# A change to a kernel

A Trainium2 kernel in raw Bass. Each change is traced through the code before it is run; then its result is given, and at the end why.

## The inputs

From the reference program:

~~~python
kernel_name = 'mk_adaln_d1_jaxref_r4_26d60f'
~~~

The reference program's inputs, by name, type and shape:

~~~text
L0_attn_X: float32 [2, 1024, 512]
L0_attn_W_in: float32 [512, 1536]
L0_attn_b_in: float32 [1536]
L0_attn_W_out: float32 [512, 512]
L0_attn_b_out: float32 [512]
L0_attn_gamma: float32 [512]
L0_attn_beta: float32 [512]
L0_ffn_gate_w: float32 [512, 8]
L0_ffn_w_gate: float32 [8, 512, 352]
L0_ffn_w_up: float32 [8, 512, 352]
L0_ffn_w_down: float32 [8, 352, 512]
L0_ffn_sw_gate: float32 [512, 704]
L0_ffn_sw_up: float32 [512, 704]
L0_ffn_sw_down: float32 [704, 512]
L0_c: float32 [2, 512]
L0_wmod: float32 [512, 3072]
~~~

## The kernel

This version passes the check below. Parts that the changes do not touch are left out, as marked.

~~~python
import numpy as np
import concourse.bass as bass
from concourse import mybir
from contextlib import ExitStack
F32, F32R, I32 = mybir.dt.float32, mybir.dt.float32r, mybir.dt.int32
ALU, ACT, AX = mybir.AluOpType, mybir.ActivationFunctionType, mybir.AxisListType
P = 128
B, S, D = 2, 1024, 512
T = B * S
NT = T // P
GT = 4
GN = GT * P
NG = T // GN
DC = D // P
ROT = D // 2
EPS = 1e-5
E, H, HS = 8, 352, 704
SM = [min(P, HS - P * m) for m in range(-(-HS // P))]
RM = [min(P, H - P * m) for m in range(-(-H // P))]
NS, NR = len(SM), len(RM)
# ... lines 21 to 23 left out
COLS = ROUNDS * E * CT
TCOLS = COLS + CT
# ... lines 26 to 36 stand in the diff
    def dram(name, shape, dt=F32):
        return nc.dram_tensor(name, shape, dt, kind="Internal").ap()
    mod_d = dram("mod_d", [B, 6 * D])
    base_d = dram("base_d", [T, D])
# ... lines 41 to 44 left out
    with ctx:
        ctx.enter_context(nc.allow_non_contiguous_dma(reason="vectors of a few hundred values"))
        def sem(name):
            return ctx.enter_context(nc.semaphore(name))
        def region(stack):
            return lambda name, shape, dt=F32: stack.enter_context(nc.sbuf_tensor(name, shape, dt))
        sb = region(ctx)
        with ExitStack() as r_phase:
            al = region(r_phase)
# ... lines 54 to 59 stand in the diff
            wkv = al("wkv", [P, 2, 2, DC, D], F32R)
            cos = al("cos", [P, S])
            sin = al("sin", [P, S])
            sq = al("sq", [P, 2, GN])
# ... lines 64 to 67 left out
        bc_c = sb("bc_c", [P, B, D])
        bc_ga = sb("bc_ga", [P, B, D])
        bc_gb = sb("bc_gb", [P, B, D])
        bout, mabs = bc_gb[:, 0, :], bc_gb[0:B, 1, :]
        ident = sb("ident", [P, P])
# ... lines 73 to 76 left out
        scT = sb("scT", [P, DC, B])
        gb_col = sb("gb_col", [P, 2, DC])
        b_col = sb("b_col", [P, 3, DC])
# ... lines 80 to 82 left out
        mv = sb("mv", [P, GT, 2])
        ve = sb("ve", [P, GT])
        rs = sb("rs", [P, GT])
# ... lines 86 to 88 left out
        gw = sb("gw", [P, DC, E])
# ... lines 90 to 92 left out
        gi = sb("gi", [P, 2, CT], I32)
        si = sb("si", [P, 2, CT], I32)
        wc = sb("wc", [P, 2, 2, CT])
# ... lines 96 to 102 stand in the diff
                atmp = al1("atmp", [P, 2, GN])
                kv = al1("kv", [P, 5, GN])
                rk = al1("rk", [P, 2, GN])
                rv = al1("rv", [P, 2, GN])
                mrow = al1("mrow", [B, D])
            qa = al("qa", [P, 2, DC, GN], F32R)
            tmp = al("tmp", [P, DC, GN])
            stage = al("stage", [P, 2, 2 * D])
            rows = al("rows", [P, GT, D])
            hx = al("hx", [P, GT, D])
        with ExitStack() as s_phase:
            al = region(s_phase)
# ... lines 115 to 142 left out
            ewst = al("ewst", [P, 2, NR * D])
            tab = al("tab", [P, TCOLS, 2], I32)
# ... lines 145 to 168 stand in the diff
        w_mm, a_done, a_ready = sem("w_mm"), sem("a_done"), sem("a_ready")
        q_mm, qa_hi, qa_lo, y_mm = sem("q_mm"), sem("qa_hi"), sem("qa_lo"), sem("y_mm")
        base_in = [sem(f"base_in{j}") for j in range(GT)]
        x2_ready, h2_half, h2_ready = sem("x2_ready"), sem("h2_half"), sem("h2_ready")
        x2_out = [sem(f"x2_out{j}") for j in range(GT)]
        h2_out = [sem(f"h2_out{j}") for j in range(GT)]
        t2_mm, t2_hi, t2_lo, lg_mm = sem("t2_mm"), sem("t2_hi"), sem("t2_lo"), sem("lg_mm")
# ... lines 176 to 180 left out
        s_gu_mm, s_silu, s_mul, s_hi, s_lo = sem("s_gu_mm"), sem("s_silu"), sem("s_mul"), sem("s_hi"), sem("s_lo")
# ... lines 182 to 186 left out
        idx_ready, picked_in = sem("idx_ready"), sem("picked_in")
        wc_ready, gs_ready, gsel_ready = sem("wc_ready"), sem("gs_ready"), sem("gsel_ready")
        rt_mm, rt_hi, rt_lo = sem("rt_mm"), sem("rt_hi"), sem("rt_lo")
        gu_mm, r_silu, r_mul, r_hi, r_lo = sem("gu_mm"), sem("r_silu"), sem("r_mul"), sem("r_hi"), sem("r_lo")
        down_mm, y_ready, y_out, added = sem("down_mm"), sem("y_ready"), sem("y_out"), sem("added")
# ... lines 192 to 205 stand in the diff
                return [(sd[0:SM[m], part, m, :], src[0:SM[m], (m % 2) * D:(m % 2 + 1) * D]) for m in (2 * h, 2 * h + 1)]
            ks = slice(2 * h, 2 * h + 2)
# ... lines 208 to 210 left out
            dst = wq[:, part, ks, :] if w == "Q" else wkv[:, part, w == "V", ks, :]
            return [(dst[:, :, 0:ROT].rearrange("p k (two f) -> p k two f", two=2),
                     src[:, :, 0:ROT].rearrange("p k (f two) -> p k two f", two=2)),
                    (dst[:, :, ROT:D], src[:, :, ROT:D])]
        block = ctx.enter_context(nc.Block())
# ... lines 216 to 229 stand in the diff
                    sp.dma_start(dst[:, 0:HS], src).then_inc(piece_in[n % 2], 16)
                    return
                if w == "sdown":
                    at = 2 * h * P
                    dst = dst.rearrange("p (k n) -> p k n", k=2)
# ... lines 235 to 241 left out
                dst = dst.rearrange("p (k n) -> p k n", k=2)
                if w == "O" and h == 0:
                    src = W_out[0:ROT, :].rearrange("(p k) n -> p k n", k=2)
                elif w == "O":
                    src = W_out[half, :].rearrange("(k p) n -> p k n", k=2)
# ... lines 247 to 323 stand in the diff
                sp.dma_start(rows[:, j, :], tile_rows(base_d, t)).then_inc(base_in[j], 16)
            for t in range(GT):
# ... lines 326 to 328 left out
            for g in range(NG):
# ... lines 330 to 335 left out
                for j in range(GT):
# ... lines 337 to 339 left out
                    sp.wait_ge(h2_ready, t + 1)
                    sp.dma_start(tile_rows(h2_d, t), hx[:, j, :]).then_inc(h2_out[j], 16)
# ... lines 342 to 347 stand in the diff
                if t >= 2:
                    sp.wait_ge(s_out[t % 2], 16 * (t // 2))
                sp.wait_ge(x2_out[t % GT], 16 * (t // GT + 1))
                sp.dma_start(xrow[:, t % 2, :], tile_rows(x2_d, t)).then_inc(x2_in[t % 2], 16)
# ... lines 352 to 356 left out
            def load_expert(w, par, pieces=range(3)):
                e = w % E if isinstance(w, int) else sp.snap(w % E)
                before = None if isinstance(w, int) else [sp.snap(3 * w + q - 1) for q in range(3)]
                for q in pieces:
                    slot = (par + q) % 2
# ... lines 362 to 365 left out
                    if q < 2:
                        src = (w_gate, w_up)[q][bass.ds(e, 1), :, :].rearrange("e (k p) n -> p (e k) n", p=P)
                        dst = ewst[:, slot, 0:DC * H].rearrange("p (k n) -> p k n", k=DC)
                        sp.dma_start(dst, src).then_inc(ew_in[q], 16)
                    else:
                        full = H // P
                        dst = ewst[:, slot, 0:full * D].rearrange("p (k n) -> p k n", k=full)
# ... lines 373 to 396 left out
        def _(pool):
            steps = [0]
            def link(ins):
                steps[0] += 1
                ins.then_inc(pool_step, 1)
                pool.wait_ge(pool_step, steps[0])
# ... lines 403 to 410 left out
            pool.affine_select(out=upper[:, :], in_=ones[:, :], compare_op=ALU.is_gt, fill=0.0,
                               base=0, pattern=[[1, P]], channel_multiplier=-1).then_inc(consts, 1)
# ... lines 413 to 443 stand in the diff
                link(pool.tensor_tensor(kv[:, 3, :], kv[:, 3, :], cos[:, at], ALU.mult))
                link(pool.tensor_tensor(kv[:, 3, :], kv[:, 2, :], kv[:, 3, :], ALU.add))
                pool.tensor_tensor(kv[:, 2, :], rv[:, 0, :], rv[:, 1, :], ALU.subtract).then_inc(v_turned, 1)
            def token_weights(g):
                pool.wait_ge(nrm_ready, g + 1)
                if g:
# ... lines 450 to 465 stand in the diff
                norm_power(2 * NG + g)
                for j in range(GT):
                    pool.wait_ge(h2_half, GT * g + j + 1)
                    pool.tensor_tensor(hx[:, j, :], hx[:, j, :], bc_s[:, g // 2, :], ALU.add).then_inc(h2_ready, 1)
# ... lines 470 to 517 left out
        def _(act):
            def split_hi(n):
                w, h = PIECES[n]
                arrived(act, n)
                for dst, src in split_views(n, 0):
                    last = nc.scalar.activation(dst, src, ACT.Copy)
                last.then_inc(hi_done, 1)
# ... lines 525 to 535 left out
            def copy_kv(g, n):
                i, m = KV_ORDER[n]
                N = 8 * g + n
                act.wait_ge(kv_mm, N + 1)
                if n < 4 and g:
                    act.wait_ge(a_done, DC * g)
                if n >= 4:
                    act.wait_ge(prod, DC * g + (1, 2, 2, 3)[n - 4])
                bias = b_col[:, i, m:m + 1]
                src = bank[KV_BANKS[n % 4]][:, :]
                nc.scalar.activation(kv[:, KV_SLOT[n], :], src, ACT.Identity, bias=bias).then_inc(kv_copied, 1)
                if N >= 2:
                    act.wait_ge(sq_mm, N - 1)
                nc.scalar.activation(sq[:, n % 2, :], src, ACT.Square, bias=bias).then_inc(sq_ready, 1)
            act.wait_ge(c_in, 16 * B)
# ... lines 551 to 568 stand in the diff
                for m in range(DC):
                    act.wait_ge(q_mm, DC * g + m + 1)
                    if g == 0:
                        act.wait_ge(t_lo, NT)
                        act.wait_ge(a_done, NT)
                    else:
                        act.wait_ge(y_mm, GT * g)
                        act.wait_ge(lg_mm, g)
                        act.wait_ge(t2_lo, DC * g)
                    src = bank[Q_BANKS[(DC * g + m) % 3]][:, :]
                    col = dict(bias=a_col[:, b, 1, m:m + 1], scale=a_col[:, b, 0, m:m + 1])
                    nc.scalar.activation(tmp[:, m, :], src, ACT.Identity, **col)
                    nc.scalar.activation(qa[:, 0, m, :], src, ACT.Identity, **col).then_inc(qa_hi, 1)
            def transposed2(g):
                for k in range(DC):
                    n = DC * g + k
                    act.wait_ge(t2_mm, n + 1)
                    src = bank[T2_BANKS[k % 2]][:, :]
                    if k == 0:
                        act.wait_ge(qa_lo, DC * (g + 1))
                    nc.scalar.activation(tmp[:, k, :], src, ACT.Copy)
                    nc.scalar.activation(xt[:, g, 0, k, :], src, ACT.Copy).then_inc(t2_hi, 1)
# ... lines 591 to 604 left out
            def shared(g):
                for m in range(NS):
                    s_silu_of(g, m)
                    if m:
                        s_hi_of(g, m - 1)
                    if g == 0 and m >= 3:
                        split_hi(25 + m)
                s_hi_of(g, NS - 1)
# ... lines 613 to 656 left out
            act.wait_ge(a_done, NT)
            act.wait_ge(sq_mm, 8 * NG)
            scaled_q(0)
# ... lines 660 to 670 stand in the diff
            shared(2)
# ... lines 672 to 695 left out
        def _(dve):
            steps = [0]
            def link(ins):
                steps[0] += 1
                ins.then_inc(dve_step, 1)
                dve.wait_ge(dve_step, steps[0])
            def split_lo(n):
                i = SPLITS.index(PIECES[n])
                arrived(dve, n)
                dve.wait_ge(hi_done, i + 1)
                his = split_views(n, 0)
                for (dst, src), (hi, _) in zip(split_views(n, 1), his):
                    last = dve.tensor_tensor(dst, src, hi.bitcast(F32), ALU.subtract)
# ... lines 709 to 715 stand in the diff
                    dve.wait_ge(mod_out, 16 * i)
                if w in ("sa", "sb"):
                    dve.tensor_copy(row, src).then_inc(mod_row, 1)
                elif w in ("ca", "cb"):
                    dve.tensor_scalar_add(row, src, 1.0).then_inc(mod_row, 1)
                else:
                    link(dve.tensor_copy(row, src))
                    link(dve.scalar_tensor_tensor(mabs, row, -1.0, row, ALU.mult, ALU.max))
                    dve.tensor_scalar(row, row, 0.0, 2.0, ALU.is_ge, ALU.mult)
# ... lines 725 to 731 stand in the diff
                for j in range(GT):
# ... lines 733 to 751 stand in the diff
                for j in range(GT):
                    last = dve.tensor_tensor(hx[:, j, :], hx[:, j, :], bc_c[:, b, :], ALU.mult)
                link(last)
# ... lines 755 to 765 stand in the diff
                    dve.tensor_tensor(xt[:, g, 1, k, :], atmp[:, k % 2, :], xt[:, g, 0, k, :].bitcast(F32),
                                      ALU.subtract).then_inc(t_lo, 1)
# ... lines 768 to 783 left out
            def sum_products(g):
                dve.wait_ge(w_mm, g + 1)
                dve.wait_ge(prod, DC * (g + 1))
                for m in range(DC):
                    weighted = kv[:, (0, 1, 2, 4)[m], :]
                    dve.tensor_tensor_reduce(out=weighted, in0=weighted,
                                             in1=bank[W_BANK][:, :], scale=1.0, scalar=0.0, op0=ALU.mult,
                                             op1=ALU.add, accum_out=a_part[:, g, m:m + 1]).then_inc(a_done, 1)
            def finish_a(b):
                n = NG // B
                dve.wait_ge(a_done, DC * n * (b + 1))
# ... lines 795 to 810 stand in the diff
                    finish_a(0)
# ... lines 812 to 815 left out
                    second_norm(g + 1)
# ... lines 817 to 859 stand in the diff
                dve.wait_ge(s_silu, n + 1)
                dve.tensor_tensor(gbuf[n % 3][0:r, :], gbuf[n % 3][0:r, :], bank[UP_BANKS[m % 2]][0:r, :], ALU.mult)\
                    .then_inc(s_mul, 1)
# ... lines 863 to 868 left out
            def shared(g):
                for m in range(NS):
                    s_mul_of(g, m)
                    if m:
                        s_lo_of(g, m - 1)
                    if g == 0 and m >= 3:
                        split_lo(25 + m)
                s_lo_of(g, NS - 1)
# ... lines 877 to 953 left out
            def expert_lo(w, par, q):
# ... lines 955 to 961 left out
                for r, a, z, at in parts:
                    last = dve.tensor_tensor(ew[par][0:r, 1, a:z], ewst[0:r, slot, at:at + z - a],
# ... lines 964 to 999 left out
            dve.wait_ge(bc_in, 16 * 5)
# ... lines 1001 to 1015 stand in the diff
            top_two()
            shared(1)
# ... lines 1018 to 1050 left out
        def _(pe):
            def product3(dst, a, b, first, last):
                nc.tensor.matmul(dst, a[0], b[0], start=first, stop=False)
                nc.tensor.matmul(dst, a[0], b[1], start=False, stop=False)
                return nc.tensor.matmul(dst, a[1], b[0], start=False, stop=last)
            def mod_matmul(i):
                w = MODS[i]
# ... lines 1058 to 1069 stand in the diff
                pe.wait_ge(xn_ready, GT * (g + 1))
                for k in range(DC):
                    n = DC * g + k
                    if n >= 2:
# ... lines 1074 to 1089 stand in the diff
                last.then_inc(kv_mm, 1)
            def square_sums(g, n):
# ... lines 1092 to 1097 left out
                                            ones[:, 0:1], start=n == 0 and j == 0, stop=n == 7 and j == GT - 1,
                                            skip_group_check=True)
# ... lines 1100 to 1106 stand in the diff
                    last = nc.tensor.matmul(bank[W_BANK][:, j * P:(j + 1) * P], wtok[:, j:j + 1].to_broadcast([P, P]),
                                            ident[:, :], start=True, stop=True)
                last.then_inc(w_mm, 1)
            def q_matmul(g, chunks=range(DC)):
                for m in chunks:
                    n = DC * g + m
                    if n >= 3:
                        pe.wait_ge(qa_hi, n - 2)
                    for k in range(DC):
                        last = product3(bank[Q_BANKS[n % 3]][:, :], [wq[:, s, k, m * P:(m + 1) * P] for s in range(2)],
                                        [xt[:, g, s, k, :] for s in range(2)], k == 0, k == DC - 1)
# ... lines 1118 to 1126 stand in the diff
                    kv_matmul(g, n)
                    if n == 0 and g:
# ... lines 1129 to 1148 stand in the diff
                    if n >= 2:
                        pe.wait_ge(s_mul, n - 1)
                    for i, to in enumerate((GATE_BANKS, UP_BANKS)):
                        for k in range(DC):
                            last = product3(bank[to[m % 2]][0:r, :], [sgu[:, s, i, k, m * P:m * P + r] for s in range(2)],
                                            [xt[:, g, s, k, :] for s in range(2)], k == 0, k == DC - 1)
                    last.then_inc(s_gu_mm, 1)
# ... lines 1156 to 1181 left out
            def expert_gate_up(u, par):
                for c in range(2 * NR):
# ... lines 1184 to 1189 left out
                    for i, to in enumerate((GATE_BANKS, UP_BANKS)):
                        for k in range(DC):
                            col = (i * DC + k) * H + m * P
# ... lines 1193 to 1195 left out
            def expert_down(u, par):
                pe.wait_ge(ew_lo, 3 * u + 3)
                for j in range(CT):
# ... lines 1199 to 1203 left out
                    for m in range(NR):
                        r, col = RM[m], 2 * DC * H + m * D
                        last = product3(bank[DOWN_BANKS[(par + j) % 2]][:, :],
# ... lines 1207 to 1228 stand in the diff
                    if n >= 2:
                        pe.wait_ge(t2_hi, n - 1)
                    for j in range(GT):
# ... lines 1232 to 1237 stand in the diff
                    for k in range(DC):
# ... lines 1239 to 1246 stand in the diff
                    if g == NG - 1:
                        pe.wait_ge(t2_lo, NT)
# ... lines 1249 to 1291 left out
~~~

## The check

Each version is built for the chip and then run in the instruction-level simulator with its race detector on. The run must end, and the outputs must be finite and agree with the reference within bounds. A version can fail by a data race, a semaphore race, a deadlock, NaN or inf, wrong values, a read of memory that it has not written, or a refusal by the build. The simulator fills memory that was never written with NaN and refuses most reads of bytes that still belong to an earlier tile.

## Change 1, to the kernel above

~~~diff
--- before.py
+++ after.py
@@ -26,11 +26,12 @@
 HALF = CAP // 2
 EW = 2 * DC * H + NR * D
 MOD = ["sa", "ca", "ga", "sb", "cb", "gb"]
-WEIGHTS = ["sa", "ca", "K", "V", "ga", "sb", "cb", "Q", "O", "gb"]
+WEIGHTS = ["sa", "ca", "K", "V", "ga", "sb", "cb", "gb", "Q", "O"]
 PIECES = [(w, h) for w in WEIGHTS for h in range(2)]
 PIECES += [(w, k) for k in range(DC) for w in ("sgate", "sup")]
 PIECES += [("sdown", k) for k in range(NS // 2)]
 MODS = [w for w in WEIGHTS if w in MOD]
+EARLY = 8
 SPLITS = [p for p in PIECES if p[0] not in MOD]
 def build(nc, X, W_in, b_in, W_out, b_out, gamma, beta, gate_w, w_gate, w_up, w_down,
           sw_gate, sw_up, sw_down, c, wmod, cos_t, sin_t, out):
@@ -54,6 +55,10 @@
             ew0 = al("ew0", [P, 2, EW], F32R)
             ht0 = al("ht0", [P, 2, DC, CAP], F32R)
             picked = al("picked", [P, CT, D])
+        with ExitStack() as start:
+            al = region(start)
+            al("xt_head", [P, NG // 2, 2 * DC * GN])
+            early = al("early", [P, EARLY, 2 * D])
         xt = sb("xt", [P, NG, 2, DC, GN], F32R)
         with ExitStack() as a1_phase:
             al = region(a1_phase)
@@ -96,7 +101,13 @@
         begin = sb("begin", [P, 5])
         with ExitStack() as a_phase:
             al = region(a_phase)
+            with ExitStack() as a1_phase:
+                rows1 = region(a1_phase)("rows1", [P, GT, D])
             wq = al("wq", [P, 2, DC, D], F32R)
+            with ExitStack() as a1_phase:
+                al1 = region(a1_phase)
+                xn = al1("xn", [P, GT, D])
+                hb = al1("hb", [P, 2, D])
             wo = al("wo", [P, 2, DC, D], F32R)
             with ExitStack() as a1_phase:
                 al1 = region(a1_phase)
@@ -145,24 +156,26 @@
             w01 = al("w01", [P, 2, TCOLS])
             gidx = al("gidx", [P, TCOLS], I32)
         gbuf = [a[:, 0, :] for a in (bc_s, bc_c, bc_ga)]
-        modrow = [mrow[:, :]] * 5 + [sq[0:B, 0, :]]
+        a1_rows = (rows, rows1)
+        ygate = bc_gb
         bank = [ctx.enter_context(nc.psum_tensor(f"bank{i}", [P, GN], F32)) for i in range(8)]
         T_BANKS, KV_BANKS, NORM_BANK, W_BANK = (0, 1), (2, 3, 4, 5), 6, 7
         GATE_BANKS, UP_BANKS, DOWN_BANKS, RT_BANKS = (2, 4), (3, 5), (6, 7), (0, 1)
         Q_BANKS, Y_BANKS, T2_BANKS, LG_BANK = (2, 3, 4), (6, 7), (0, 5), 1
         consts = sem("consts")
-        small_in = sem("small_in")
+        small_in, bias_in, table_in = sem("small_in"), sem("bias_in"), sem("table_in")
         c_in = sem("c_in")
         sc_ready = sem("sc_ready")
+        early_in = [sem(f"early_in{i}") for i in range(EARLY)]
         piece_in = [sem(f"piece_in{i}") for i in range(2)]
         mod_mm, mod_row, mod_out, bc_in = sem("mod_mm"), sem("mod_row"), sem("mod_out"), sem("bc_in")
         bout_in = sem("bout_in")
         hi_done, lo_done = sem("hi_done"), sem("lo_done")
-        x_in = [sem(f"x_in{j}") for j in range(GT)]
+        x_in = [sem(f"x_in{j}") for j in range(2 * GT)]
         dve_step, pool_step, act_step = sem("dve_step"), sem("pool_step"), sem("act_step")
         ve_ready, rs_ready = sem("ve_ready"), sem("rs_ready")
         h_ready, h_read, base_ready = sem("h_ready"), sem("h_read"), sem("base_ready")
-        base_out = [sem(f"base_out{j}") for j in range(GT)]
+        base_out = [sem(f"base_out{j}") for j in range(2 * GT)]
         xn_ready, t_mm, t_hi, t_lo = sem("xn_ready"), sem("t_mm"), sem("t_hi"), sem("t_lo")
         kv_mm, kv_copied, sq_ready, sq_mm = sem("kv_mm"), sem("kv_copied"), sem("sq_ready"), sem("sq_mm")
         v_turned, prod, nrm_ready, w_ready = sem("v_turned"), sem("prod"), sem("nrm_ready"), sem("w_ready")
@@ -192,14 +205,19 @@
         ew, ht = (ew0, ew1), (ht0, ht1)
         EW_PART = [(0, DC * H), (DC * H, 2 * DC * H), (2 * DC * H, EW)]
         def arrived(eng, n):
-            eng.wait_ge(piece_in[n % 2], 16 * (n // 2 + 1 + (n == len(PIECES) - 1)))
+            if n < EARLY:
+                return eng.wait_ge(early_in[n], 16)
+            n -= EARLY
+            eng.wait_ge(piece_in[n % 2], 16 * (n // 2 + 1 + (n == len(PIECES) - EARLY - 1)))
+        def piece_slot(n):
+            return early[:, n, :] if n < EARLY else stage[:, n % 2, :]
         def tile_rows(ap, t):
             return ap[t * P:(t + 1) * P, :]
         KV_ORDER = [(0, 0), (0, 1), (1, 0), (1, 1), (0, 2), (1, 2), (0, 3), (1, 3)]
         KV_SLOT = [0, 1, 2, 3, 2, 3, 4, 3]
         def split_views(n, part):
             w, h = PIECES[n]
-            src = stage[:, n % 2, :]
+            src = piece_slot(n)
             if w in ("sgate", "sup"):
                 return [(sgu[:, part, w == "sup", h, :], src[:, 0:HS])]
             if w == "sdown":
@@ -216,14 +234,15 @@
         @block.sync
         def _(sp):
             def load_piece(n):
-                if n >= 2:
+                if n >= EARLY + 2:
                     w, h = PIECES[n - 2]
                     if w in MOD:
                         sp.wait_ge(mod_mm, 2 * MODS.index(w) + h + 1)
                     else:
                         sp.wait_ge(lo_done, SPLITS.index(PIECES[n - 2]) + 1)
                 w, h = PIECES[n]
-                dst = stage[:, n % 2, :]
+                dst = piece_slot(n)
+                arrives = early_in[n] if n < EARLY else piece_in[n % 2]
                 half = slice(2 * h * P, 2 * (h + 1) * P)
                 if w in ("sgate", "sup"):
                     src = (sw_gate if w == "sgate" else sw_up)[h * P:(h + 1) * P, :]
@@ -247,77 +266,87 @@
                 else:
                     col = D * ("Q", "K", "V").index(w) if w in "QKV" else D * MOD.index(w)
                     src = (W_in if w in "QKV" else wmod)[half, col:col + D].rearrange("(k p) n -> p k n", k=2)
-                sp.dma_start(dst, src).then_inc(piece_in[n % 2], 16)
+                sp.dma_start(dst, src).then_inc(arrives, 16)
             def load_x(t):
-                if t >= GT:
-                    sp.wait_ge(base_out[t % GT], 16 * (t // GT))
-                sp.dma_start(rows[:, t % GT, :], tile_rows(X, t)).then_inc(x_in[t % GT], 16)
+                slot, g = t % (2 * GT), t // GT
+                if g >= 2:
+                    sp.wait_ge(base_out[slot], 16 * (g // 2))
+                sp.dma_start(a1_rows[g % 2][:, t % GT, :], tile_rows(X, t)).then_inc(x_in[slot], 16)
             def store_base(t):
+                slot, g = t % (2 * GT), t // GT
                 sp.wait_ge(base_ready, t + 1)
-                sp.dma_start(tile_rows(base_d, t), rows[:, t % GT, :]).then_inc(base_out[t % GT], 16)
+                sp.dma_start(tile_rows(base_d, t), a1_rows[g % 2][:, t % GT, :]).then_inc(base_out[slot], 16)
             def store_mod(i):
                 col = D * MOD.index(MODS[i])
                 sp.wait_ge(mod_row, i + 1)
-                sp.dma_start(mod_d[:, col:col + D], modrow[i]).then_inc(mod_out, 16)
+                sp.dma_start(mod_d[:, col:col + D], mrow[:, :]).then_inc(mod_out, 16)
             def spread_mod(i):
                 w = MODS[i]
                 col = D * MOD.index(w)
                 sp.wait_ge(mod_out, 16 * (i + 1))
                 dst = {"sa": bc_s, "ca": bc_c, "ga": bc_ga, "sb": bc_s, "cb": bc_c, "gb": bc_gb}[w]
-                if w in ("sb", "cb", "gb"):
+                if w in ("sb", "cb"):
                     sp.wait_ge(h_ready, NT)
+                if w == "gb":
                     sp.wait_ge(h_read, NT)
+                    sp.wait_ge(x2_ready, NT)
                 sp.dma_start(dst[:, :, :], mod_d[:, col:col + D].partition_broadcast(P)).then_inc(bc_in, 16)
             for b in range(B):
                 sp.dma_start(cT[:, :, b], c[b, :].rearrange("(k p) -> p k", p=P)).then_inc(c_in, 16)
-            for n in range(2):
+            for n in range(4):
                 load_piece(n)
             for t in range(GT):
                 load_x(t)
-            for n in range(2, 4):
+            for n in range(4, EARLY):
                 load_piece(n)
             sp.dma_start(gb_col[:, 0, :], gamma.rearrange("(k p) -> p k", p=P)).then_inc(small_in, 16)
             sp.dma_start(gb_col[:, 1, :], beta.rearrange("(k p) -> p k", p=P)).then_inc(small_in, 16)
-            for i, part in enumerate((1, 2, 0)):
-                seg = b_in[part * D:(part + 1) * D]
-                sp.dma_start(b_col[:, i, 0:2], seg[0:ROT].rearrange("(p k) -> p k", k=2)).then_inc(small_in, 16)
-                sp.dma_start(b_col[:, i, 2:4], seg[ROT:D].rearrange("(k p) -> p k", p=P)).then_inc(small_in, 16)
-            sp.dma_start(gw[:, :, :], gate_w.rearrange("(k p) e -> p k e", p=P)).then_inc(small_in, 16)
-            sp.dma_start(cos[:, :], cos_t).then_inc(small_in, 16)
-            sp.dma_start(sin[:, :], sin_t).then_inc(small_in, 16)
-            sp.dma_start(bout, b_out.partition_broadcast(P)).then_inc(bout_in, 16)
             for i in range(2):
                 store_mod(i)
                 spread_mod(i)
-            for n in range(4, 10):
-                load_piece(n)
+            load_piece(8)
+            load_piece(9)
+            sp.dma_start(bout, b_out.partition_broadcast(P)).then_inc(bout_in, 16)
+            for i, part in enumerate((1, 2, 0)):
+                seg = b_in[part * D:(part + 1) * D]
+                sp.dma_start(b_col[:, i, 0:2], seg[0:ROT].rearrange("(p k) -> p k", k=2)).then_inc(bias_in, 16)
+                sp.dma_start(b_col[:, i, 2:4], seg[ROT:D].rearrange("(k p) -> p k", p=P)).then_inc(bias_in, 16)
+            for t in range(GT, 2 * GT):
+                load_x(t)
+            sp.dma_start(cos[:, :], cos_t).then_inc(table_in, 16)
+            sp.dma_start(sin[:, :], sin_t).then_inc(table_in, 16)
+            sp.dma_start(gw[:, :, :], gate_w.rearrange("(k p) e -> p k e", p=P)).then_inc(table_in, 16)
             store_mod(2)
             spread_mod(2)
             load_piece(10)
             load_piece(11)
-            for t in range(2 * GT):
+            for t in range(GT):
                 store_base(t)
-                load_x(GT + t)
+                load_x(2 * GT + t)
             store_mod(3)
             load_piece(12)
             load_piece(13)
+            for t in range(GT, 2 * GT):
+                store_base(t)
+                load_x(2 * GT + t)
+            store_mod(4)
+            load_piece(14)
+            load_piece(15)
             for t in range(2 * GT, 3 * GT):
                 store_base(t)
-                load_x(GT + t)
-            store_mod(4)
-            for n in range(14, 18):
-                load_piece(n)
+            store_mod(5)
+            load_piece(16)
+            load_piece(17)
             for t in range(3 * GT, NT):
                 store_base(t)
             spread_mod(3)
             spread_mod(4)
             load_piece(18)
             load_piece(19)
-            store_mod(5)
-            spread_mod(5)
             def load_base(t):
                 j = t % GT
-                sp.wait_ge(base_out[j], 16 * NG)
+                for slot in (j, GT + j):
+                    sp.wait_ge(base_out[slot], 16 * NG // 2)
                 if t >= GT:
                     sp.wait_ge(x2_out[j], 16 * (t // GT))
                     sp.wait_ge(h2_half, t - GT + 1)
@@ -342,6 +371,7 @@
                 if g == 0:
                     sp.dma_start(out[T:T + CAP, :], X[0:CAP, :]).then_inc(pad_in, 16)
             load_piece(30)
+            spread_mod(5)
             sp.wait_ge(tab_ready, 1)
             sp.dma_start(slot_d.rearrange("(p c) two -> p c two", p=P), tab[:, 0:COLS, :]).then_inc(slot0_out, 16)
             def load_x2(t):
@@ -413,31 +443,30 @@
             def norm_power(n):
                 pool.wait_ge(ve_ready, n + 1)
                 pool.tensor_tensor(rs[:, :], ve[:, :], nhalf[:, 0:GT], ALU.pow).then_inc(rs_ready, 1)
-            def base_rows(g):
-                b = g // (NG // B)
-                def add_bias(j):
-                    pool.wait_ge(h_ready, GT * g + j + 1)
-                    pool.tensor_tensor(rv[:, j % 2, :], hx[:, j, :], bout, ALU.add).then_inc(h_read, 1)
-                def finish(j):
-                    pool.wait_ge(h_read, GT * g + j + 1)
-                    link(pool.tensor_tensor(rv[:, j % 2, :], rv[:, j % 2, :], bc_ga[:, b, :], ALU.mult))
-                    pool.tensor_tensor(rows[:, j, :], rows[:, j, :], rv[:, j % 2, :], ALU.add)\
-                        .then_inc(base_ready, 1)
-                add_bias(0)
-                add_bias(1)
+            def add_bias(g, j):
+                pool.wait_ge(h_ready, GT * g + j + 1)
+                if GT * g + j >= 2:
+                    pool.wait_ge(base_ready, GT * g + j - 1)
+                pool.tensor_tensor(hb[:, j % 2, :], hx[:, j, :], bout, ALU.add).then_inc(h_read, 1)
+            def finish_base(g, j):
+                row = a1_rows[g % 2][:, j, :]
+                pool.wait_ge(h_read, GT * g + j + 1)
+                link(pool.tensor_tensor(hb[:, j % 2, :], hb[:, j % 2, :], bc_ga[:, g // (NG // B), :], ALU.mult))
+                pool.tensor_tensor(row, row, hb[:, j % 2, :], ALU.add).then_inc(base_ready, 1)
+            def base_start(g):
+                add_bias(g, 0)
+                add_bias(g, 1)
                 norm_power(2 * g + 1)
-                finish(0)
-                pool.wait_ge(base_ready, GT * g + 1)
-                add_bias(2)
-                finish(1)
-                pool.wait_ge(base_ready, GT * g + 2)
-                add_bias(3)
-                finish(2)
-                finish(3)
+            def base_rest(g):
+                finish_base(g, 0)
+                add_bias(g, 2)
+                finish_base(g, 1)
+                add_bias(g, 3)
+                finish_base(g, 2)
+                finish_base(g, 3)
             def turn_v(g):
                 at = slice((g * GN) % S, (g * GN) % S + GN)
                 pool.wait_ge(kv_copied, 8 * g + 4)
-                pool.wait_ge(base_ready, min(GT * (g + 2), NT))
                 pool.tensor_tensor(rv[:, 0, :], kv[:, 2, :], cos[:, at], ALU.mult)
                 link(pool.tensor_tensor(rv[:, 1, :], kv[:, 3, :], sin[:, at], ALU.mult))
                 pool.tensor_tensor(kv[:, 2, :], kv[:, 2, :], sin[:, at], ALU.mult)
@@ -450,16 +479,19 @@
                     pool.wait_ge(w_mm, g)
                 link(pool.tensor_tensor(rnm[:, :, :], nrm[:, :, :], nhalf[:, :].rearrange("p (t k) -> p t k", k=2), ALU.pow))
                 pool.tensor_tensor(wtok[:, :], rnm[:, :, 0], rnm[:, :, 1], ALU.mult).then_inc(w_ready, 1)
+            norm_power(0)
             pool.wait_ge(bout_in, 16)
-            pool.wait_ge(small_in, 16 * 11)
-            norm_power(0)
+            base_start(0)
             pool.wait_ge(bc_in, 16 * 3)
-            base_rows(0)
+            base_rest(0)
+            pool.wait_ge(table_in, 16 * 3)
             for g in range(NG):
                 if g + 1 < NG:
                     norm_power(2 * g + 2)
-                    base_rows(g + 1)
+                    base_start(g + 1)
                 turn_v(g)
+                if g + 1 < NG:
+                    base_rest(g + 1)
                 token_weights(g)
             pool.wait_ge(bc_in, 16 * 5)
             for g in range(NG):
@@ -551,18 +583,20 @@
             nc.scalar.activation(scT[:, :, :], cT[:, :, :], ACT.Silu).then_inc(sc_ready, 1)
             for n in range(4, 8):
                 split_hi(n)
-            act.wait_ge(small_in, 16 * 11)
+            act.wait_ge(small_in, 16 * 2)
             transposed(0)
+            act.wait_ge(bias_in, 16 * 6)
             for g in range(NG):
-                for n in range(6):
+                for n in range(7):
                     copy_kv(g, n)
                 if g + 1 < NG:
                     transposed(g + 1)
-                copy_kv(g, 6)
+                else:
+                    split_hi(16)
+                    split_hi(17)
                 copy_kv(g, 7)
-                if g == 1:
-                    for n in range(14, 18):
-                        split_hi(n)
+            split_hi(18)
+            split_hi(19)
             def scaled_q(g):
                 b = g // 2
                 act.wait_ge(a_ready, b + 1)
@@ -660,11 +694,12 @@
             for g in range(NG):
                 for n in range(20 + 2 * g, 22 + 2 * g):
                     split_hi(n)
-                if g == NG - 1:
-                    shared(0)
-                transposed2(g)
+                if g:
+                    transposed2(g - 1)
                 if g + 1 < NG:
                     scaled_q(g + 1)
+            shared(0)
+            transposed2(NG - 1)
             act.wait_ge(lg_ready, 1)
             nc.scalar.activation(sc[:, :, :], sc[:, :, :], ACT.Exp).then_inc(exp_ready, 1)
             shared(1)
@@ -709,7 +744,7 @@
                 last.then_inc(lo_done, 1)
             def mod_vector(i):
                 w = MODS[i]
-                row = modrow[i]
+                row = mrow[:, :]
                 src = bank[W_BANK][0:B, :]
                 dve.wait_ge(mod_mm, 2 * i + 2)
                 if i:
@@ -725,7 +760,7 @@
                     link(dve.tensor_scalar_max(mabs, mabs, 0.25))
                     dve.scalar_tensor_tensor(row, row, -1.0, mabs, ALU.add, ALU.mult)\
                         .then_inc(mod_row, 1)
-            def variance(n, src):
+            def statistics(src):
                 for j in range(GT):
                     last = dve.bn_stats(st6[:, j, :], src[:, j, :])
                 link(last)
@@ -733,19 +768,20 @@
                     last = dve.bn_aggr(mv[:, j, :], st6[:, j, :])
                 link(last)
                 dve.tensor_scalar_add(ve[:, :], mv[:, :, 1], EPS).then_inc(ve_ready, 1)
-                dve.wait_ge(rs_ready, n + 1)
-            def norm_rows(j, src):
-                return dve.tensor_scalar(hx[:, j, :], src[:, j, :], mv[:, j, 0:1], rs[:, j:j + 1],
+            def norm_rows(j, dst, src):
+                return dve.tensor_scalar(dst[:, j, :], src[:, j, :], mv[:, j, 0:1], rs[:, j:j + 1],
                                          ALU.subtract, ALU.mult)
+            def x_statistics(g):
+                for j in range(GT):
+                    dve.wait_ge(x_in[g % 2 * GT + j], 16 * (g // 2 + 1))
+                statistics(a1_rows[g % 2])
             def first_norm(g):
                 b = g // (NG // B)
-                for j in range(GT):
-                    dve.wait_ge(x_in[j], 16 * (g + 1))
-                variance(2 * g, rows)
+                dve.wait_ge(rs_ready, 2 * g + 1)
                 if g:
-                    dve.wait_ge(t_mm, DC * g)
-                for j in range(GT):
-                    last = norm_rows(j, rows)
+                    dve.wait_ge(h_read, GT * g)
+                for j in range(GT):
+                    last = norm_rows(j, hx, a1_rows[g % 2])
                 link(last)
                 if g == 0:
                     dve.wait_ge(bc_in, 16 * 2)
@@ -755,11 +791,13 @@
                 for j in range(GT):
                     dve.tensor_tensor(hx[:, j, :], hx[:, j, :], bc_s[:, b, :], ALU.add).then_inc(h_ready, 1)
                 dve.wait_ge(h_ready, GT * (g + 1))
-                variance(2 * g + 1, hx)
+                statistics(hx)
             def second_norm(g):
-                for j in range(GT):
-                    dve.wait_ge(h_read, GT * g + j + 1)
-                    norm_rows(j, hx).then_inc(xn_ready, 1)
+                dve.wait_ge(rs_ready, 2 * g + 2)
+                if g:
+                    dve.wait_ge(t_mm, DC * g)
+                for j in range(GT):
+                    norm_rows(j, xn, hx).then_inc(xn_ready, 1)
             def transposed_lo(g):
                 for k in range(DC):
                     dve.wait_ge(t_hi, DC * g + k + 1)
@@ -795,16 +833,19 @@
                 link(dve.tensor_tensor(a_col[:, b, 0, :], a_part[:, n * b, :], a_part[:, n * b + 1, :], ALU.add))
                 link(dve.tensor_scalar(a_col[:, b, 0, :], a_col[:, b, 0, :], 0.5, 0.5, ALU.mult, ALU.add))
                 dve.tensor_tensor(a_col[:, b, 1, :], a_col[:, b, 0, :], b_col[:, 2, :], ALU.mult).then_inc(a_ready, 1)
+            x_statistics(0)
             mod_vector(0)
             mod_vector(1)
             for n in range(4, 8):
                 split_lo(n)
-            mod_vector(2)
-            dve.wait_ge(small_in, 16 * 11)
             first_norm(0)
             second_norm(0)
             transposed_lo(0)
+            mod_vector(2)
+            dve.wait_ge(table_in, 16 * 3)
             for g in range(NG):
+                if g + 1 < NG:
+                    x_statistics(g + 1)
                 if g:
                     sum_products(g - 1)
                 if g == 2:
@@ -817,43 +858,53 @@
                 product(g, 2)
                 if g + 1 < NG:
                     transposed_lo(g + 1)
+                else:
+                    split_lo(16)
+                    split_lo(17)
                 product(g, 3)
                 dve.wait_ge(sq_mm, 8 * (g + 1))
                 if g:
                     dve.wait_ge(w_ready, g)
                 dve.tensor_copy(nrm[:, :, :], bank[NORM_BANK][:, 0:2 * GT].rearrange("p (t k) -> p t k", k=2))\
                     .then_inc(nrm_ready, 1)
-                if g < 2:
+                if g < 3:
                     mod_vector(3 + g)
-                if g == 1:
-                    for n in range(14, 18):
-                        split_lo(n)
             sum_products(NG - 1)
             finish_a(1)
-            mod_vector(5)
+            split_lo(18)
+            split_lo(19)
             def qa_lo_parts(g):
                 for m in range(DC):
                     dve.wait_ge(qa_hi, DC * g + m + 1)
                     dve.tensor_tensor(qa[:, 1, m, :], tmp[:, m, :], qa[:, 0, m, :].bitcast(F32), ALU.subtract)\
                         .then_inc(qa_lo, 1)
-            def residual_norm(g):
-                b = g // (NG // B)
+            def residual(g):
                 for j in range(GT):
                     t = GT * g + j
                     dve.wait_ge(y_mm, t + 1)
-                    if g:
-                        dve.wait_ge(t2_mm, DC * g)
+                    link(dve.tensor_tensor(ygate[:, j % 2, :], bank[Y_BANKS[t % 2]][:, :], bc_ga[:, g // (NG // B), :],
+                                           ALU.mult))
+                    dve.wait_ge(base_in[j], 16 * (g + 1))
+                    dve.tensor_tensor(rows[:, j, :], rows[:, j, :], ygate[:, j % 2, :], ALU.add).then_inc(x2_ready, 1)
+                dve.wait_ge(x2_ready, GT * (g + 1))
+                statistics(rows)
+            def ffn_norm(g):
+                dve.wait_ge(rs_ready, 2 * NG + g + 1)
+                if g:
+                    dve.wait_ge(t2_mm, DC * g)
+                    for j in range(GT):
                         dve.wait_ge(h2_out[j], 16 * g)
-                    link(dve.tensor_tensor(hx[:, j, :], bank[Y_BANKS[t % 2]][:, :], bc_ga[:, b, :], ALU.mult))
-                    dve.wait_ge(base_in[j], 16 * (g + 1))
-                    dve.tensor_tensor(rows[:, j, :], rows[:, j, :], hx[:, j, :], ALU.add).then_inc(x2_ready, 1)
-                dve.wait_ge(x2_ready, GT * (g + 1))
-                variance(2 * NG + g, rows)
-                for j in range(GT):
-                    last = norm_rows(j, rows)
+                for j in range(GT):
+                    last = norm_rows(j, hx, rows)
                 link(last)
                 for j in range(GT):
-                    dve.tensor_tensor(hx[:, j, :], hx[:, j, :], bc_c[:, b, :], ALU.mult).then_inc(h2_half, 1)
+                    dve.tensor_tensor(hx[:, j, :], hx[:, j, :], bc_c[:, g // (NG // B), :], ALU.mult)\
+                        .then_inc(h2_half, 1)
+            def transposed2_lo(g):
+                for k in range(DC):
+                    dve.wait_ge(t2_hi, DC * g + k + 1)
+                    dve.tensor_tensor(xt[:, g, 1, k, :], tmp[:, k, :], xt[:, g, 0, k, :].bitcast(F32),
+                                      ALU.subtract).then_inc(t2_lo, 1)
             def s_mul_of(g, m):
                 n = NS * g + m
                 r = SM[m]
@@ -1001,15 +1052,14 @@
             for g in range(NG):
                 for n in range(20 + 2 * g, 22 + 2 * g):
                     split_lo(n)
-                residual_norm(g)
-                if g == NG - 1:
-                    shared(0)
-                for k in range(DC):
-                    dve.wait_ge(t2_hi, DC * g + k + 1)
-                    dve.tensor_tensor(xt[:, g, 1, k, :], tmp[:, k, :], xt[:, g, 0, k, :].bitcast(F32),
-                                      ALU.subtract).then_inc(t2_lo, 1)
+                residual(g)
+                if g:
+                    transposed2_lo(g - 1)
+                ffn_norm(g)
                 if g + 1 < NG:
                     qa_lo_parts(g + 1)
+            shared(0)
+            transposed2_lo(NG - 1)
             gate_scores()
             dve.wait_ge(bc_in, 16 * 6)
             shared_rows(0)
@@ -1058,12 +1108,12 @@
                 if i:
                     pe.wait_ge(mod_row, i)
                 if i > 3:
-                    pe.wait_ge(a_done, DC if i == 4 else NT)
+                    pe.wait_ge(a_done, DC * (i - 3))
                 for h in range(2):
                     n = PIECES.index((w, h))
                     arrived(pe, n)
                     for k in range(2):
-                        last = nc.tensor.matmul(bank[W_BANK][0:B, :], scT[:, 2 * h + k, :], stage[:, n % 2, k * D:(k + 1) * D],
+                        last = nc.tensor.matmul(bank[W_BANK][0:B, :], scT[:, 2 * h + k, :], piece_slot(n)[:, k * D:(k + 1) * D],
                                                 start=h + k == 0, stop=h + k == 2)
                     last.then_inc(mod_mm, 1)
             def transposes(g):
@@ -1074,16 +1124,16 @@
                         pe.wait_ge(t_hi, n - 1)
                     for j in range(GT):
                         last = nc.tensor.transpose(bank[T_BANKS[k % 2]][:, j * P:(j + 1) * P],
-                                                   hx[:, j, k * P:(k + 1) * P], ident[:, :])
+                                                   xn[:, j, k * P:(k + 1) * P], ident[:, :])
                     last.then_inc(t_mm, 1)
             def kv_matmul(g, n):
                 i, m = KV_ORDER[n]
                 N = 8 * g + n
-                if n == 0:
-                    pe.wait_ge(t_lo, DC * (g + 1))
                 if N >= 4:
                     pe.wait_ge(sq_ready, N - 3)
                 for k in range(DC):
+                    if n == 0:
+                        pe.wait_ge(t_lo, DC * g + k + 1)
                     last = product3(bank[KV_BANKS[n % 4]][:, :],
                                     [wkv[:, s, i, k, m * P:(m + 1) * P] for s in range(2)],
                                     [xt[:, g, s, k, :] for s in range(2)], k == 0, k == DC - 1)
@@ -1100,7 +1150,7 @@
                 last.then_inc(sq_mm, 1)
             def spread_weights(g):
                 pe.wait_ge(w_ready, g + 1)
-                pe.wait_ge(mod_row, min(4 + g, 5))
+                pe.wait_ge(mod_row, min(4 + g, 6))
                 if g:
                     pe.wait_ge(a_done, DC * g)
                 for j in range(GT):
@@ -1118,9 +1168,10 @@
                     last.then_inc(q_mm, 1)
             pe.wait_ge(consts, 4)
             pe.wait_ge(sc_ready, 1)
-            for i in range(3):
-                mod_matmul(i)
+            mod_matmul(0)
+            mod_matmul(1)
             transposes(0)
+            mod_matmul(2)
             pe.wait_ge(lo_done, 4)
             for g in range(NG):
                 for n in range(8):
@@ -1129,20 +1180,18 @@
                         spread_weights(g - 1)
                     if n:
                         square_sums(g, n - 1)
-                    if n == 5 and g + 1 < NG:
+                    if n == 7 and g + 1 < NG:
                         transposes(g + 1)
-                if g == 0:
-                    mod_matmul(3)
-                if g == 1:
-                    mod_matmul(4)
+                if g < 3:
+                    mod_matmul(3 + g)
                 if g == NG - 1:
-                    pe.wait_ge(lo_done, 8)
+                    pe.wait_ge(lo_done, 6)
                     pe.wait_ge(sq_ready, 8 * NG)
                     q_matmul(0, range(3))
                 square_sums(g, 7)
             spread_weights(NG - 1)
             q_matmul(0, range(3, DC))
-            mod_matmul(5)
+            pe.wait_ge(lo_done, 8)
             def shared_gate_up(g):
                 for m in range(NS):
                     n, r = NS * g + m, SM[m]
@@ -1207,22 +1256,21 @@
                                         [gtR[0:r, s, m, j * P:(j + 1) * P] for s in range(2)],
                                         [ew[par][0:r, s, col:col + D] for s in range(2)], m == 0, m == NR - 1)
                     last.then_inc(down_mm, 1)
-            for g in range(NG):
-                pe.wait_ge(qa_lo, DC * (g + 1))
-                for j in range(GT):
-                    t = GT * g + j
-                    if t >= 2:
-                        pe.wait_ge(x2_ready, t - 1)
-                    for m in range(DC):
-                        last = product3(bank[Y_BANKS[t % 2]][:, :], [qa[:, s, m, j * P:(j + 1) * P] for s in range(2)],
-                                        [wo[:, s, m, :] for s in range(2)], m == 0, m == DC - 1)
-                    last.then_inc(y_mm, 1)
-                if g + 1 < NG:
-                    q_matmul(g + 1, range(3))
-                else:
-                    pe.wait_ge(lo_done, SPLITS.index(("sup", DC - 1)) + 1)
-                    shared_gate_up(0)
-                    pe.wait_ge(s_mul, NS)
+            def y_matmul(g):
+                for pair in range(GT // 2):
+                    for chunks in (range(DC - 1), range(DC - 1, DC)):
+                        for j in (2 * pair, 2 * pair + 1):
+                            t = GT * g + j
+                            if chunks[0] == 0 and t >= 2:
+                                pe.wait_ge(x2_ready, t - 1)
+                            for m in chunks:
+                                if j == 0 or m == DC - 1:
+                                    pe.wait_ge(qa_lo, DC * g + m + 1)
+                                last = product3(bank[Y_BANKS[t % 2]][:, :], [qa[:, s, m, j * P:(j + 1) * P] for s in range(2)],
+                                                [wo[:, s, m, :] for s in range(2)], m == 0, m == DC - 1)
+                            if chunks[0]:
+                                last.then_inc(y_mm, 1)
+            def transposes2(g):
                 pe.wait_ge(h2_ready, GT * (g + 1))
                 for k in range(DC):
                     n = DC * g + k
@@ -1232,6 +1280,7 @@
                         last = nc.tensor.transpose(bank[T2_BANKS[k % 2]][:, j * P:(j + 1) * P],
                                                    hx[:, j, k * P:(k + 1) * P], ident[:, :])
                     last.then_inc(t2_mm, 1)
+            def gate_logits(g):
                 pe.wait_ge(t2_hi, DC * (g + 1))
                 for j in range(GT):
                     t = GT * g + j
@@ -1239,8 +1288,18 @@
                         last = nc.tensor.matmul(bank[LG_BANK][:, t * E:(t + 1) * E], tmp[:, k, j * P:(j + 1) * P],
                                                 gw[:, k, :], start=k == 0, stop=k == DC - 1)
                 last.then_inc(lg_mm, 1)
+            for g in range(NG):
+                y_matmul(g)
+                if g:
+                    transposes2(g - 1)
+                    gate_logits(g - 1)
                 if g + 1 < NG:
-                    q_matmul(g + 1, range(3, DC))
+                    q_matmul(g + 1)
+            pe.wait_ge(lo_done, SPLITS.index(("sup", DC - 1)) + 1)
+            shared_gate_up(0)
+            pe.wait_ge(s_mul, NS)
+            transposes2(NG - 1)
+            gate_logits(NG - 1)
             pe.wait_ge(lo_done, len(SPLITS))
             for g in range(NG):
                 if g:
~~~

### Trace

1. Hunks in order.
 - WEIGHTS: gb moves before Q and O, and EARLY = 8 is added.
 - `early` is laid in the second half of `xt`.
 - `rows1` is laid under `wq`; `xn` and `hb` under `wo`.
 - `modrow` becomes `mrow`; `ygate` aliases `bc_gb`; new `bias_in`, `table_in`, `early_in`; `x_in` and `base_out` get 8 entries.
 - `arrived` is shifted by EARLY; `piece_slot` takes `early` for n < EARLY and `stage` otherwise.
 - SP: loads, `store_base` and `spread_mod` are reordered; `load_base` waits two slots; `spread_mod(5)` follows piece 30.
 - Pool: `hb` replaces `rv`; base work is split into start and rest.
 - ACT: first phase resequenced; in the second phase `transposed2(g - 1)` precedes `scaled_q(g + 1)`.
 - DVE: statistics are separated from norms; residual and ffn_norm are split; `transposed2_lo(g - 1)` is delayed.
 - PE: `xn` transposes, per-chunk waits, `y_matmul`, and `transposes2(g - 1)` with `gate_logits(g - 1)` moved after `y_matmul(g)`.

2. Does `early` fit and stay intact? `xt` is 4·2·4·512·4 = 64 KiB per partition, `xt_head` 2·8·512·4 = 32 KiB, `early` 8·1024·4 = 32 KiB, so `early` covers groups 2 and 3 of `xt`. Pieces 0..3 are read by `mod_matmul(0)` and `mod_matmul(1)`, pieces 4..7 by the K and V splits. ACT and DVE finish those splits before `transposed(0)`, and PE waits `lo_done` 4 before any KV product. Group 2 is written only after that. This closes.

3. Piece counts: piece 8 uses `piece_in[0]` and is awaited at 16·(0+1). `load_piece(10)` waits for piece 8, which is ga: `mod_mm >= 2*2+0+1` = 5, supplied by `mod_matmul(2)`. Pieces 8 and 9 have fresh stage slots, since `n >= EARLY + 2` begins at 10. The counts agree.

4. MODS is still sa, ca, ga, sb, cb, gb, and `mod_matmul(3 + g)` for g < 3 covers 3, 4, 5. `a_done` is awaited at DC·(i-3): 4 for i=4, 8 for i=5. At the end of g=2, `sum_products(0)` and `sum_products(1)` have been issued, giving 8. `spread_weights(g)` waits `mod_row` 4, 5, 6, 6; DVE makes the sixth at the end of g=2, before it needs `w_mm` 3. No stall there.

5. New name `xn`: DVE writes it in `second_norm` and increments `xn_ready`; PE reads it after `xn_ready` GT·(g+1). The rewrite waits `t_mm` DC·g. `hb` rewrites wait `base_ready` GT·g+j-1: for j=2, g=0 this is 1, given by `finish_base(0, 0)` just before. `hx` rewrites in `first_norm` wait `h_read` GT·g for Pool's reads, and DVE's own reads of `hx` in `second_norm` are covered by its `t_hi` waits in `transposed_lo`, which follow `xn_ready` through PE and ACT. These close.

6. `rows1` lies in the first 8 KiB of `wq`, which is part 0. Is the last store of `rows1` finished before `split_hi(16)` writes `wq[:, 0, 0:2, :]`? SP issues piece 16 before `store_base(12)`. `split_hi` waits only `arrived(act, n)`; ACT's preceding `copy_kv` waits concern kv products, not `base_out`. `load_base` waits `base_out[slot] >= 32`, but on SP, later. In the printed lines nothing orders the store DMA's read of row 12 or 13 before ACT's write. The store is issued once `base_ready` reaches 13 or 14, and the split comes after most of group 3's KV work, so the overlap in time is unlikely although the edge is missing. This stays open as a possible data race.

7. The second phase, ACT side. `scaled_q` past its first lines is untouched:
 `act.wait_ge(q_mm, DC * g + m + 1)`, then for g > 0
 `act.wait_ge(y_mm, GT * g)`, `act.wait_ge(lg_mm, g)`, `act.wait_ge(t2_lo, DC * g)`.
 ACT at loop g=0 runs `split_hi(20)`, `split_hi(21)`, skips `transposed2`, then calls `scaled_q(1)`. That needs `q_mm` 5, `y_mm` 4, `lg_mm` 1 and `t2_lo` 4 before the first `qa_hi` of group 1, value 5.

8. Who supplies `lg_mm` 1? The printed increment is in `gate_logits(g)`. PE's new loop at g=0 runs `y_matmul(0)`, skips `if g:`, and runs `q_matmul(1)`. `gate_logits(0)` is issued in the g=1 trip, after `y_matmul(1)`. In `q_matmul(1)`, m=0 gives n=4, waiting `qa_hi` 2; m=2 gives n=6, waiting 4; these are met by `scaled_q(0)`. At m=3, n=7, `pe.wait_ge(qa_hi, 5)` needs `scaled_q(1)`, which waits for `lg_mm` 1. PE holds itself there, and `gate_logits(0)` lies behind it on the same engine.

9. Can another route break the cycle? Even past n=7, `y_matmul(1)` waits `qa_lo` 5, which `qa_lo_parts(1)` gives only after `qa_hi` 5. `t2_lo` 4 fails as well: `transposed2_lo(0)` is issued on DVE in trip g=1 after `residual(1)`, needing `y_mm` 5, and the `t2_hi` it waits for comes from `transposed2(0)`, behind `scaled_q(1)` on ACT. DVE in trip 0 finishes `ffn_norm(0)` and stops in `qa_lo_parts(1)` at `qa_hi` 5. ACT, PE and DVE are all held, independent of timing.

10. Remaining overlap of `tmp`: `transposed2(0)` waits `qa_lo` 4 although `scaled_q(1)` filled `tmp`. Its `t2_mm` wait would come after PE passed `qa_lo` 8 in `y_matmul(1)`, so that access would be ordered. `ygate` aliases `bc_gb`, and `spread_mod(5)` waits `x2_ready` NT before overwriting it; `bout` is last read before `h_read` NT. Both are covered.

11. Ranking: the cycle `scaled_q(1)` → `lg_mm` 1 → `gate_logits(0)` → `q_matmul(1)` at n=7 → `qa_hi` 5 → `scaled_q(1)` is certain on every schedule. The missing `base_out` edge of step 6 occurs earlier in the program and could be reported first, but its accesses lie far apart in time. The forecast is that the run stops with ACT on `lg_mm`, PE on `qa_hi` and DVE on `qa_hi`.

Verdict before the run: it deadlocks (chance of passing: 2 in 100).

### Result

The version failed with a data race.

~~~text
RaceCondition: Single-core race (core 0)
WRITE(wq) without proper synchronization with prior op READ(rows1) that updates base_out4 to 32, but this WRITE only waited on base_out4 >= 16. The prior op is SDMA packets on HWDGE queue of SP (qSPDynamicHW) engines 0,1,2,3,4,5,6,7,8,9,10,11,12,13,14,15 (#69 on engine 0).
Prior Instruction I-159 :  SP DMACopy wait:S[base_ready]>=13 out=[dt.float32@base_d_set+786432:[[512, 128], [1, 512]]] in=[dt.float32@rows1_set:[[2048, 128], [1, 512]]] queue=qSPDynamicHW mode=Copy oob_is_err=True cce_op=AluOpType.bypass single_packet=False ant_dge_precooked=True  update:S[base_out4]+=16
Current Instruction I-1285 : ACT Activation wait:S[piece_in0]>=80 out=[dt.float32r@wq_set:[[4096, 128], [512, 2], [1, 256]]] in=[dt.float32@stage_set:[[2048, 128], [512, 2], [1, 2], [2, 128]], 0, 1, 0] func=ActivationFunctionType.Copy 
~~~

## Trying a fix

Step 6 found it: `split_hi(16)` (I-1285) overwrites `rows1` while tile 12's store (I-159) may still read; `base_out4` must reach 32. `split_hi(17)` likewise. Steps 7 to 9's deadlock needs `scaled_q` one group behind; `mrow`, now under `tmp`, wants `mod_out` 96.

~~~diff
--- before.py
+++ after.py
@@ -593,4 +593,6 @@
                     transposed(g + 1)
                 else:
+                    for slot in range(GT, 2 * GT):
+                        act.wait_ge(base_out[slot], 16 * NG // 2)
                     split_hi(16)
                     split_hi(17)
@@ -608,6 +610,7 @@
                     else:
                         act.wait_ge(y_mm, GT * g)
-                        act.wait_ge(lg_mm, g)
-                        act.wait_ge(t2_lo, DC * g)
+                        if g > 1:
+                            act.wait_ge(lg_mm, g - 1)
+                            act.wait_ge(t2_lo, DC * (g - 1))
                     src = bank[Q_BANKS[(DC * g + m) % 3]][:, :]
                     col = dict(bias=a_col[:, b, 1, m:m + 1], scale=a_col[:, b, 0, m:m + 1])
@@ -691,4 +694,5 @@
             act.wait_ge(a_done, NT)
             act.wait_ge(sq_mm, 8 * NG)
+            act.wait_ge(mod_out, 16 * len(MODS))
             scaled_q(0)
             for g in range(NG):
~~~

Slots 4 to 7 reach 32 without needing any later ACT work, so the new wait ends. `scaled_q(g)` now follows `transposed2(g - 2)`, whose `tmp` readers give `lg_mm` g - 1 and `t2_lo` DC·(g - 1); `y_mm` covers `qa` and the older `tmp`. `q_matmul(1)` can then proceed. The main risk is an unseen dependency in left-out lines of the second phase, which the run never reached. No buffer grows. Chance of passing: 76 in 100.

The patched version passed the check.

The passing run confirms that the patched version, not run on a chip, has no race or deadlock here. The patch cures both, but no hunk was tested alone. "`mrow`, now under `tmp`" is wrong: it already lay there. What is new is that the sixth row uses it. The `mod_out` wait was not needed: piece 16 follows that store on SP's rings, where a later packet's write comes after an earlier packet's read, and `split_hi(16)` waits for the full count of piece 16 before `scaled_q(0)` writes `tmp`. `split_hi(16)` now also waits for stores 14 and 15, whose rows only `split_hi(17)` overwrites.

## Why change 1 failed

Memory that a DMA reads may be overwritten only by an access that is ordered after that read. A wait on the DMA's full completion count gives that order: by the Trainium skill ("DMA: Bandwidth & Descriptors") only the full count means that all the data has landed. A later DMA's write on the same rings is ordered after the read too, but here piece 16 is issued before the store of tile 12. Before the change the base rows lay only in `rows`, which shares no bytes with `wq`. A late read on a chip would put weights into `base_d`; actual damage is uncertain.

The second rule: an engine cannot pass a wait whose supplier stands behind it in a cycle of engines.

The trace in hindsight. Step 6 found the pair, the bytes and the missing edge, then called the overlap "unlikely" and left it "open". Step 11 put it below the deadlock because "its accesses lie far apart in time". The race detector does not judge distance in time; it fails accesses that nothing orders. The printed code could settle it: `split_hi(16)` waits only for its piece, and the printed waits for 32 on slot 4 stand in `load_base` on SP. The place is in the first phase, before `scaled_q(1)`, so it is met first.

The deadlock of steps 7 to 9 holds by the code, but the failing run stopped before it. The patched version does not have it: `scaled_q(1)` no longer waits for `lg_mm` or `t2_lo`, and `scaled_q(2)` asks for `lg_mm` 1, which `gate_logits(0)` gives before `q_matmul(2)`.

To carry over. When a buffer is laid over one that a DMA still stores from, look for what orders each overwrite after that store's read, such as a wait on the store's full completion count, by the overwriting engine or by one that it has waited for since, a wait on the full count of a later DMA that writes on all the rings the store used, or, where the overwrite is itself a DMA's write, its place behind the store on the same rings. Rank a missing edge by where it stands in the program, not by how far apart in time the accesses seem.
